# A change to a kernel

A Trainium2 kernel in raw Bass. Each change is traced through the code before it is run; then its result is given, and at the end why.

## The inputs

From the reference program:

~~~python
kernel_name = 'mk_metaformer_d1_conv_nhwc256_r4_46091d'
~~~

The reference program's inputs, by name, type and shape:

~~~text
x: float32 [16, 56, 56, 64]
L0_conv_W_qkv: float32 [64, 192]
L0_conv_W_proj: float32 [64, 64]
L0_conv_b_proj: float32 [64]
L0_conv_W_k: float32 [64, 64]
L0_conv_W_gt: float32 [64, 64]
L0_ffn_gate_w: float32 [64, 8]
L0_ffn_gate_b: float32 [8]
L0_ffn_w1: float32 [8, 64, 256]
L0_ffn_b1: float32 [8, 256]
L0_ffn_w2: float32 [8, 256, 64]
L0_ffn_b2: float32 [8, 64]
~~~

## The kernel

This version passes the check below. Parts that the changes do not touch are left out, as marked.

~~~python
from contextlib import ExitStack
import concourse.bass as bass
from concourse import mybir
F32 = mybir.dt.float32
BF16 = mybir.dt.bfloat16
I32 = mybir.dt.int32
U32 = mybir.dt.uint32
ALU = mybir.AluOpType
ACT = mybir.ActivationFunctionType
AX = mybir.AxisListType.X
B, N, C = 16, 3136, 64
TP = 112
# ... lines 13 to 16 left out
ND = KEEP // 2
NS = ND // TP
NU = ND - R_MERGE
MN = NU + ND
H, HD = 8, C // 8
TOPK = MN // 8
SCALE = float(HD) ** -0.5
QP, QT = 122, 9
MP = QP * QT
SC = MP // 3
E, F = 8, 256
CAP = -(-5 * B * N // (4 * E))
XP, XG = 98, 4
# ... lines 30 to 32 left out
WIN = 8
# ... lines 34 to 37 left out
FMAX = 3.4028234e38
assert NT * TP == N and NS * TP == ND and MP == MN + 1 and NG * XP * XG == CAP
class Chain:
    def __init__(self, eng, sem):
        self.eng, self.sem, self.n = eng, sem, 0
    def then(self, ins):
        self.n += 1
        ins.then_inc(self.sem, 1)
        self.eng.wait_ge(self.sem, self.n)
    def after(self, ins, behind):
        self.n += 1
        ins.then_inc(self.sem, 1)
        if self.n > behind:
            self.eng.wait_ge(self.sem, self.n - behind)
    def all(self):
        if self.n:
            self.eng.wait_ge(self.sem, self.n)
    def clear(self):
        self.eng.sem_clear(self.sem)
        self.n = 0
def apart(eng, k):
    eng.sem_inc(k.passed, 1)
def tensors(nc, ctx):
    def sb(name, shape, dt=F32):
        return ctx.enter_context(nc.sbuf_tensor(name, shape, dt))
# ... lines 63 to 69 left out
def constants(nc, k, d):
    with ExitStack() as ctx:
        sb, ps, sem = tensors(nc, ctx)
# ... lines 73 to 76 left out
        raw = sb("wk_raw", [C, C])
# ... lines 78 to 106 left out
        def _(pe):
            pe.wait_ge(loaded, 16 * 9)
            pe.wait_ge(made, 4)
            pe.transpose(ptr[:, :], raw[:, :], k.ident[0:C, 0:C]).then_inc(turned, 1)
        @block.gpsimd
        def _(pool):
            pool.wait_ge(k.started, 1)
            pool.memset(k.pad[:, :], 1.0).then_inc(made, 1)
# ... lines 115 to 135 left out
            pool.iota(k.slot[:, :, :], pattern=[[0, QT], [1, 2 * WIN]], base=1, channel_multiplier=0, **kw).then_inc(made, 1)
# ... lines 137 to 140 left out
            pool.affine_select(out=k.pad[:, QT - 1:QT], in_=k.pad[:, QT - 1:QT], compare_op=ALU.not_equal,
                               fill=0.0, base=-(QP - 1), pattern=[[0, 1]], channel_multiplier=1).then_inc(made, 1)
            pool.wait_ge(made, 17)
BEHIND = [0, 1, 8, 10, 11, 12, 13, 14, 15, 16]
MARKS = 4
def rank(nc, k, d):
    with ExitStack() as ctx:
        sb, ps, sem = tensors(nc, ctx)
# ... lines 149 to 151 left out
        s1, mean, vs, ve, sd, r0, nt_, rs, sc = (small[:, i, :] for i in range(9))
# ... lines 153 to 164 left out
        ahead = sb("r_ahead", [1, NT])
# ... lines 166 to 191 left out
        def _(sp):
# ... lines 193 to 195 left out
            def body(i, u, first, more):
# ... lines 197 to 201 left out
                sp.dma_start(d.pr[bass.ds(b * NT, NT), :], prT[:, :]).then_inc(prob_stored, 16)
                sp.wait_ge(prob_stored, 16 * b + 16)
                row = d.pr[bass.ds(b * NT, NT), :].rearrange("(a j) p -> a (j p)", a=1)
                sp.dma_start(bcs[u][:, :], row.partition_broadcast(TP)).then_inc(prob_in, 16)
# ... lines 206 to 214 left out
        def _(pe):
            def sums(b, u):
                pe.wait_ge(normed, b + 1)
                for j in range(NT):
                    mm = pe.matmul(pc[0:C, 0:1], xls[u][:, j, :], k.ones[0:TP, 0:1], start=j == 0, stop=j == NT - 1)
                mm.then_inc(summed, 1)
# ... lines 221 to 230 left out
            def spread_max(b, u):
                pe.wait_ge(max_one, b + 1)
                pe.matmul(pc[0:TP, 2:3], k.ones[0:1, 0:TP], col[0:1, 3:4], start=True, stop=True).then_inc(max_all, 1)
            def add_up(b, u):
                pe.wait_ge(sum_one, b + 1)
                pe.matmul(pc[0:TP, 3:4], k.ones[0:TP, 0:TP], col[0:TP, 4:5], start=True, stop=True).then_inc(sum_all, 1)
# ... lines 237 to 240 left out
            def body(i, u, first, more):
# ... lines 242 to 245 left out
                for j in range(NT):
                    if j < NT - 1:
                        pe.wait_ge(compared, (NT - 1) * b + j + 1)
                        apart(pe, k)
                        for m in range(j + 1, NT):
                            mm = pe.matmul(pk[:, m:m + 1], greater[j % MARKS][:, m * TP:(m + 1) * TP], minus[:, :],
                                           start=False, stop=m == NT - 1 and j == NT - 2)
                        mm.then_inc(added, 1)
# ... lines 254 to 274 left out
        def _(dve):
# ... lines 276 to 279 left out
            def centre(b, u):
# ... lines 281 to 283 left out
                dve.tensor_tensor(xc[:, :, :], xt[:, :, :], mean.unsqueeze(2).to_broadcast([TP, NT, C]),
                                  ALU.subtract).then_inc(centred, 1)
# ... lines 286 to 298 left out
            def repeat_gate(b, u):
                dve.wait_ge(gated, b + 1)
                dve.tensor_scalar(gtb[:, :], k.ones[0:C, 0:TP], pc[0:C, 1:2], SCALE, ALU.mult, ALU.mult).then_inc(gtb_made, 1)
            def score(b, u):
                dve.wait_ge(weighted, b + 1)
                dve.wait_ge(normed, b + 1)
                link.then(dve.tensor_tensor(sq[:, :, :], xls[u][:, :, :], pw[:, :].unsqueeze(1).to_broadcast([TP, NT, C]), ALU.mult))
                link.then(dve.tensor_reduce(sc, sq[:, :, :], AX, ALU.add))
                dve.tensor_reduce(col[0:TP, 2:3], sc, AX, ALU.max).then_inc(maxed, 1)
            def largest(b, u):
                dve.wait_ge(max_turned, b + 1)
                dve.tensor_reduce(col[0:1, 3:4], pc[0:1, 16:16 + TP], AX, ALU.max).then_inc(max_one, 1)
            def exponentials(b, u):
# ... lines 312 to 325 left out
                dve.tensor_reduce(col[0:TP, 4:5], e, AX, ALU.add).then_inc(sum_one, 1)
# ... lines 327 to 334 left out
            def body(i, u, first, more):
# ... lines 336 to 338 left out
                for j in range(NT):
                    at, to = j * TP, (j + 1) * TP
# ... lines 341 to 359 left out
                dve.sem_inc(taken, 1)
# ... lines 361 to 369 left out
def count_ahead(dve, link, k, values, own, cnt, junk, tiles):
    n = tiles * TP
    for j in range(tiles):
        at, to = j * TP, (j + 1) * TP
# ... lines 374 to 378 left out
        link.after(dve.scalar_tensor_tensor(out=junk[2][:, 0:TP], in0=values[:, at:to], scalar=own[:, j:j + 1],
                                            in1=k.lower[:, :], op0=ALU.is_equal, op1=ALU.mult,
                                            accum_out=cnt[:, 2, j:j + 1]), 1)
# ... lines 382 to 388 left out
def merge(nc, k, d):
    with ExitStack() as ctx:
        sb, ps, sem = tensors(nc, ctx)
# ... lines 392 to 398 left out
        top = sb("m_top", [TP, NS, WIN])
# ... lines 400 to 436 left out
        def _(sp):
# ... lines 438 to 440 left out
            sp.sem_inc(left, 1)
            def body(b, more):
                sp.wait_ge(mx_out, b + 1)
                sp.dma_start(d.mx[bass.ds(b * NS, NS), :], mxT[:, :]).then_inc(mx_stored, 16)
                sp.wait_ge(mx_stored, 16 * b + 16)
                row = d.mx[bass.ds(b * NS, NS), :].rearrange("(a j) p -> a (j p)", a=1)
                sp.dma_start(bc[:, :], row.partition_broadcast(TP)).then_inc(mx_in, 16)
# ... lines 448 to 460 left out
                sp.sem_inc(left, 1)
# ... lines 462 to 465 left out
        def _(pe):
            pe.wait_ge(ready, 1)
            def guess(b):
                for t in range(QT):
                    mm = pe.matmul(pa[0][0:C, 0, 0:C], qkt[:, 1, t, :], qkt[:, 1, t, :], start=t == 0, stop=t == QT - 1)
                for t in range(QT):
                    mm = pe.matmul(pa[0][0:C, 1, 0:1], qkt[:, 1, t, :], k.ones[0:QP, 0:1], start=t == 0, stop=t == QT - 1)
                mm.then_inc(gram, 1)
                pe.wait_ge(bdiag, b + 1)
                for t in range(QT):
                    mm = pe.matmul(pa[1][0:QP, t // 5, (t % 5) * (C + H):(t % 5 + 1) * (C + H)],
                                   qkT[:, 0, t * QP:(t + 1) * QP], gbd[:, :], start=True, stop=True)
                mm.then_inc(guessed, 1)
            def body(b, first):
                pe.wait_ge(rows_in, 16 * b + 16)
                for i in range(NS):
                    g, j = split(i)
                    mm = pe.transpose(pa[0][:, g, j * TP:(j + 1) * TP], sd[:, i, :], k.ident[0:TP, 0:TP])
                mm.then_inc(rows_turned, 1)
                pe.wait_ge(rows_T, 2 * b + 2)
                apart(pe, k)
                for i in range(NS):
                    for h in range(2):
                        mm = pe.matmul(pa[1 + 2 * h][0:TP, 0, i * C:(i + 1) * C],
                                       sdT[h * C:(h + 1) * C, i * TP:(i + 1) * TP], k.wk[h * C:(h + 1) * C, :],
                                       start=True, stop=True)
                        mm.then_inc(k_made, 1)
                pe.wait_ge(metric, b + 1)
                apart(pe, k)
                for h in range(2):
                    for i in range(NS):
                        g, j = split(i)
                        mm = pe.transpose(pa[2 * h][0:C, g, j * TP:(j + 1) * TP], kq[:, i, h * C:(h + 1) * C],
                                          k.ident[0:TP, 0:TP])
                    mm.then_inc(a_turned, 1)
                pe.wait_ge(a_out, 2 * b + 2)
                pe.wait_ge(b_out, 2 * b + 2)
                for i in range(NS):
                    if i >= 2:
                        pe.wait_ge(sim_out, NS * b + i - 1)
                    for g in range(2):
                        mm = pe.matmul(pa[i % 2 * 2][0:TP, g, 0:ND // 2], aT[:, i * TP:(i + 1) * TP],
                                       bT[:, g * (ND // 2):(g + 1) * (ND // 2)], start=True, stop=True)
                    mm.then_inc(simmed, 1)
# ... lines 510 to 515 left out
                for t in range(NS):
                    for i in range(NS):
                        mm = pe.matmul(pa[0][0:TP, 0, t * (C + 1):(t + 1) * (C + 1)], om[:, i, t * TP:(t + 1) * TP],
                                       src1[:, i, :], start=i == 0, stop=i == NS - 1)
                mm.then_inc(segmented, 1)
                for i in range(NS):
                    mm = pe.matmul(pa[3][0:C, 0, 0:NU], sd[:, i, 0:C], um[:, i, :], start=i == 0, stop=i == NS - 1)
                mm.then_inc(unmerged, 1)
                pe.wait_ge(merged, b + 1)
                apart(pe, k)
                for i in range(NS):
                    g, j = split(i)
                    mm = pe.transpose(pa[2][0:C, g, j * TP:(j + 1) * TP], seg[:, i, 0:C], k.ident[0:TP, 0:TP])
                mm.then_inc(m_turned, 1)
# ... lines 530 to 548 left out
        def _(act):
# ... lines 550 to 552 left out
            def body(b, first):
# ... lines 554 to 581 left out
                act.activation(xmT[:, ND:MN], pa[3][0:C, 0, 0:NU], ACT.Copy).then_inc(xm_out, 1)
# ... lines 583 to 601 left out
        def _(pool):
            with pool.Fori(0, B) as b:
# ... lines 604 to 610 left out
                pool.tensor_tensor(rest[:, :, :], qkT[:, :, :], qkp[0][:, :, :], ALU.subtract).then_inc(cut, 1)
# ... lines 612 to 615 left out
                pool.tensor_tensor(rest[:, :, :], rest[:, :, :], qkp[1][:, :, :], ALU.subtract).then_inc(cut, 1)
# ... lines 617 to 623 left out
        def _(dve):
# ... lines 625 to 632 left out
            def estimate(b):
                dve.wait_ge(guessed, b + 1)
                for g, (t0, t1) in enumerate(((0, 5), (5, QT))):
                    r = pa[1][0:QP, g, 0:(t1 - t0) * (C + H)].rearrange("p (t c) -> p t c", c=C + H)
                    dve.tensor_tensor(prod[:, t0:t1, :], r[:, :, 0:C], qkt[:, 0, t0:t1, :], ALU.mult)
                    last = dve.tensor_scalar(st[:, 3, t0:t1, :], r[:, :, C:C + H], 1.0 / MN, None, ALU.mult)
# ... lines 639 to 648 left out
                dve.tensor_copy(k.stat[:, bass.ds(b * H, H), 0, :], st[:, 0, :, :].rearrange("p t h -> p h t"))
                dve.tensor_scalar(k.stat[:, bass.ds(b * H, H), 1, :], st[:, 2, :, :].rearrange("p t h -> p h t"),
                                  -0.5 * SLOPE, None, ALU.mult).then_inc(free, 1)
            def body(b, first):
                dve.wait_ge(k_sq, b + 1)
                dve.tensor_reduce(nrm[:, 0, :], kq[:, :, :].rearrange("p i (h c) -> p (i h) c", h=2), AX,
# ... lines 655 to 660 left out
                for i in range(NS):
                    dve.wait_ge(sim_out, NS * b + i + 1)
                    apart(dve, k)
                    link.then(dve.max(top[:, i, :], sim[i % 2][:, :]))
                    dve.max_index(ati[:, i, :], top[:, i, :], sim[i % 2][:, :]).then_inc(sim_used, 1)
                mx, at, rho, mg, rp, g0, g1, c1, rc = (small[:, i, :] for i in range(9))
                dve.tensor_copy(mx, top[:, :, 0]).then_inc(maxed, 1)
                dve.wait_ge(sim_used, NS * b + NS)
                link.then(dve.tensor_copy(at, ati[:, :, 0]))
# ... lines 670 to 677 left out
                link.then(dve.tensor_scalar(mg, rho, float(R_MERGE), None, ALU.is_lt))
                link.then(dve.tensor_scalar(rp, rho, float(R_MERGE), None, ALU.subtract))
                for i in range(NS):
                    dve.tensor_scalar(om[:, i, :], k.iota[0:TP, :], at[:, i:i + 1], mg[:, i:i + 1], ALU.is_equal, ALU.mult)
                    last = dve.tensor_scalar(um[:, i, :], k.iota[0:TP, 0:NU], rp[:, i:i + 1], None, ALU.is_equal)
                last.then_inc(onehot, 1)
                link.then(dve.tensor_scalar(g0, rho, float(ND - R_MERGE), None, ALU.add))
                link.then(dve.tensor_tensor(g1, at, g0, ALU.subtract))
                link.then(dve.tensor_tensor(g1, g1, mg, ALU.mult))
                link.then(dve.scalar_tensor_tensor(out=g1, in0=g0, scalar=k.goff[0:TP, :], in1=g1, op0=ALU.add, op1=ALU.add))
                dve.tensor_copy(k.gidx[:, bass.ds(b * NS, NS)], g1)
                link.then(dve.tensor_scalar(k.goff[:, :], k.goff[:, :], float(MP), None, ALU.add))
# ... lines 690 to 698 left out
                apart(dve, k)
                link.clear()
# ... lines 701 to 704 left out
            link.clear()
HEADS = B * H
HP = PARTS * HD
SUMK = PARTS * HP
AUG = SUMK + 2
CHUNKS = 3
CT = QT // CHUNKS
CW = CT * QP
VC = 32
NV = HD + 1
# ... lines 715 to 721 stand in the diff
FIRST_TILES = 5
COUNTS = 3
STEP = (0.9, 0.5)
# ... lines 725 to 731 stand in the diff
        sb, ps, sem = tensors(nc, ctx)
        qs, ks = ([sb(f"a_{x}{p}", [SUMK, MP], BF16) for p in range(2)] for x in ("q", "k"))
        qt, kt = ([sb(f"a_{x}{p}", [AUG, MP], BF16) for p in range(2)] for x in ("qt", "kt"))
        vh = [sb(f"a_v{p}", [QP, QT, VC]) for p in range(2)]
        sc = [sb(f"a_s{p}", [QP, QT, MN]) for p in range(2)]
# ... lines 737 to 743 stand in the diff
        weigh = sb("a_weigh", [QP, QP], BF16)
        aim = sb("a_aim", [QP, QT])
        te = [sb(f"a_te{p}", [QP, QT]) for p in range(2)]
        moved = sb("a_moved", [QP, QT])
        sums = [sb(f"a_sums{r}", [QP, QT]) for r in range(COUNTS - 1)]
        last_sums = [sb(f"a_last_sums{p}", [QP, QT]) for p in range(2)]
        peaks = sb("a_peaks", [QP, 2, QT])
        peak = sb("a_peak", [QP, QT])
        cut = sb("a_cut", [QT, 2, QP], BF16)
        near = sb("a_near", [QP, QT, QUARTERS, WIN])
        rest = sb("a_rest", [QP, QT, QUARTERS * WIN])
# ... lines 755 to 772 stand in the diff
        s_in, t_in = ([sem(f"a_{x}{p}") for p in range(2)] for x in ("s_in", "t_in"))
        block = ctx.enter_context(nc.Block())
        def wait(eng, s, value):
            if not isinstance(value, int) or value > 0:
                eng.wait_ge(s, value)
        def steps(eng, step):
            def alone(s):
# ... lines 780 to 789 stand in the diff
        @block.sync
        def _(sp):
            def operands(h, q_, k_, signal):
                for i in range(PARTS):
                    sp.dma_start(k_[i * HP:(i + 1) * HP, :], d.kT[bass.ds(h * HP, HP), :]).then_inc(signal, 16)
                    part = d.qT[bass.ds(h * HP + i * HD, HD), :].unsqueeze(0).to_broadcast([PARTS, HD, MP])
                    sp.dma_start(q_[i * HP:(i + 1) * HP, :], part).then_inc(signal, 16)
            def step(s, p, old, last, late, now, ahead):
                if not isinstance(s, int) or s + 2 < HEADS:
                    wait(sp, scored, 2 * QT * (s + 1))
                    operands(s + 2, qs[p], ks[p], s_in[p])
                if now:
                    wait(sp, peak_cut, s + 1)
                    dst = d.peak[bass.ds(2 * s, 2), :].rearrange("m (t q) -> t m q", q=QP)
# ... lines 804 to 810 stand in the diff
                if old and p == 0:
                    wait(sp, normed, s - 2)
                    pair = s // 2 - 2
                    cols = H // 2
                    dst = d.o[bass.ds((pair // cols) * MP, MP), bass.ds((pair % cols) * 2 * HD, 2 * HD)]
                    sp.dma_start(dst.rearrange("(t p) c -> p t c", p=QP), osb[:, :, :]).then_inc(o_stored, 16)
            sp.wait_ge(k.started, 2)
            operands(0, qs[0], ks[0], s_in[0])
            steps(sp, step)
# ... lines 820 to 826 stand in the diff
                wait(pe, evacuated, 2 * n - 1)
# ... lines 828 to 833 stand in the diff
                if t == 0 and late:
                    wait(pe, flagged, 2 * s)
                apart(pe, k)
                pe.matmul(psS[0:QP, HALF:2 * HALF], q_, ks[o][:, HALF:2 * HALF], start=True, stop=True)
                pe.matmul(psS[0:QP, 2 * HALF:MN], q_, ks[o][:, 2 * HALF:MN], start=True, stop=True).then_inc(scored, 1)
            def fill(h, q, j):
                n = SLOTS * h + j
# ... lines 841 to 848 stand in the diff
                    out = psT[(q + j) % 2]
# ... lines 850 to 870 stand in the diff
                wait(pe, flagged, 2 * done(s - 1))
                wait(pe, normed, s - 3)
                apart(pe, k)
                for t in range(QT):
                    mm = pe.matmul(psS[0:QP, R_AT + t * NV:R_AT + (t + 1) * NV], oT[t // CT][:, t % CT * QP:(t % CT + 1) * QP],
                                   fold[:, :], start=True, stop=True)
                mm.then_inc(folded, 1)
            def step(s, p, old, last, late, now, ahead):
                o = 1 - p
                if last:
                    for i in range(2):
                        fill(s - 2, p, i)
                if old:
                    turn_back(s)
                for i in range(SLOTS - LATE_SLOTS):
                    if now and i == 2:
                        wait(pe, peaked, s + 1)
                        wait(pe, normed, s - 2)
# ... lines 889 to 907 stand in the diff
        def _(act):
# ... lines 909 to 935 stand in the diff
                            wait(act, aimed, 5 * s + (2 if t == 0 else 3))
# ... lines 937 to 949 stand in the diff
                        if t >= 2:
                            wait(act, counted[0], QT * (s + 1) + t - 1)
                        count(0, junk[0][t % 2], sc[o], t, aim, sums[0])
            steps(act, step)
        @block.vector
        def _(dve):
            link = Chain(dve, k.chain)
            def move(s, p, r, half):
                n = FIRST_TILES if half == 0 else QT
                at = slice(0, n) if half == 0 else slice(FIRST_TILES, QT)
                slope = k.stat[:, bass.ds(s, 1), 1, at].rearrange("p a t -> p (a t)")
                wait(dve, counted[r], QT * s + n)
                link.then(dve.scalar_tensor_tensor(out=moved[:, at], in0=sums[r][:, at], scalar=float(2 * AIM - MN),
                                                   in1=slope, op0=ALU.add, op1=ALU.mult))
# ... lines 964 to 975 stand in the diff
                        mx.then_inc(windowed, 1)
                    else:
                        link.after(mx, 9)
            def order():
                link.all()
                for t in range(QT):
                    link.after(dve.max(cand[:, t, 0:WIN], near[:, t, :, :].rearrange("p g w -> p (g w)")), QT - 1)
                for t in range(QT):
                    link.after(dve.match_replace(rest[:, t, :], cand[:, t, 0:WIN],
                                                 near[:, t, :, :].rearrange("p g w -> p (g w)"), LOWEST), QT - 1)
# ... lines 986 to 994 stand in the diff
                link.then(dve.tensor_tensor(dist, half, tie, ALU.add))
                link.then(dve.tensor_tensor(pick[:, :, :], k.slot[:, :, :], dist.unsqueeze(2).to_broadcast([QP, QT, 2 * WIN]),
# ... lines 997 to 1027 stand in the diff
                                      accum_out=peaks[:, i, t:t + 1]).then_inc(evacuated, 1)
            def normalise(s, p):
                q = 1 - p
                wait(dve, folded, s - 2)
                r = psS[0:QP, R_AT:R_AT + QT * NV].rearrange("p (t c) -> p t c", c=NV)
                link.then(dve.reciprocal(rows[:, :], r[:, :, HD]))
                if q == 0:
                    wait(dve, o_stored, 8 * (s - 3))
                dve.tensor_tensor(osb[:, :, q * HD:(q + 1) * HD], r[:, :, 0:HD],
                                  rows[:, :].unsqueeze(2).to_broadcast([QP, QT, HD]), ALU.mult).then_inc(normed, 1)
            def split_peak(s):
                wait(dve, peak_turned, s + 1)
                wait(dve, peak_stored, 16 * s)
                turned = psS[0:QT, PEAK_AT:PEAK_AT + QP]
                link.then(dve.tensor_scalar(cut[:, 0, :], turned, -1.0, None, ALU.mult))
                dve.scalar_tensor_tensor(out=cut[:, 1, :], in0=turned, scalar=-1.0, in1=cut[:, 0, :], op0=ALU.mult,
                                         op1=ALU.subtract).then_inc(peak_cut, 1)
            def step(s, p, old, last, late, now, ahead):
                o = 1 - p
                l = s - 1
# ... lines 1048 to 1069 stand in the diff
                    search(l, o)
                if ahead:
# ... lines 1072 to 1098 stand in the diff
                apart(dve, k)
            for p in range(2):
# ... lines 1101 to 1108 stand in the diff
            dve.tensor_tensor(fold[:, :], fold[:, :], k.ident[0:CHUNKS * VC, 2 * VC:2 * VC + NV], ALU.add).then_inc(k.started, 1)
            steps(dve, step)
            link.all()
            link.clear()
JB = 4
PB = 8
def project(nc, k, d):
    with ExitStack() as ctx:
        sb, ps, sem = tensors(nc, ctx)
# ... lines 1118 to 1131 left out
        (idx_made, y_turned, y_out, projected, added, squared, varied, rooted, normed, t_turned, t_out,
         logits, shifted, exped, hot, counted, placed, row_made) = (sem("p_" + x) for x in (
             "idx_made", "y_turned", "y_out", "projected", "added", "squared", "varied", "rooted", "normed",
             "t_turned", "t_out", "logits", "shifted", "exped", "hot", "counted", "placed", "row_made"))
# ... lines 1136 to 1139 left out
        def batches(eng, body):
            for u in range(2):
                body(0, u, True, B > 2)
            if B > 4:
                with eng.Fori(1, B // 2 - 1) as i:
# ... lines 1145 to 1150 left out
        def _(sp):
            def load(i, u):
                b = 2 * i + u
                kept = d.xs[bass.ds(b * N, KEEP), :].rearrange("(r two) c -> r two c", two=2)
                sp.dma_start(kept[:, 1, :], d.o[bass.ds(b * MP, ND), :]).then_inc(dst_put[u], 16)
                sp.dma_start(xts[u][:, :, :], d.x[bass.ds(b * N, N), :].rearrange("(j p) c -> p j c", p=TP)).then_inc(x_in[u], 16)
                sp.wait_ge(src_in[u], 16 * NS * (i + 1))
                sp.dma_start(kept[:, 0, :].rearrange("(i p) c -> p i c", p=TP), srcs[u][:, :, :]).then_inc(src_put[u], 16)
            def body(i, u, first, more):
                b = 2 * i + u
                sp.wait_ge(normed, b + 1)
                apart(sp, k)
                sp.dma_start(d.x2[bass.ds(b * N, N), :].rearrange("(j p) c -> p j c", p=TP), x2s[u][:, :, :]).then_inc(stored[u], 16)
# ... lines 1164 to 1208 left out
        def _(pe):
            def turn(src_, turned, out, b):
                for q in range(NJ):
# ... lines 1212 to 1214 left out
                    for j in range(JB):
                        mm = pe.transpose(psT[q % 2][0:C, j * TP:(j + 1) * TP], src_[:, q * JB + j, :], k.ident[0:TP, 0:TP])
                    mm.then_inc(turned, 1)
            pe.wait_ge(row_made, 1)
            def body(i, u, first, more):
# ... lines 1220 to 1223 left out
                for j in range(NT):
                    mm = pe.matmul(psP[:, j // PB, (j % PB) * C:(j % PB + 1) * C], yT[:, j * TP:(j + 1) * TP],
                                   k.wproj[:, :], start=True, stop=True)
                mm.then_inc(projected, 1)
# ... lines 1228 to 1230 left out
                for j in range(NT):
                    mm = pe.matmul(psL[:, j * E:(j + 1) * E], tT[:, j * TP:(j + 1) * TP], k.wgate[:, :], start=True, stop=True)
                mm.then_inc(logits, 1)
# ... lines 1234 to 1236 left out
                pe.matmul(psC[:, 256:256 + NT * E], k.ones[0:TP, 0:TP], ohf, start=True, stop=True).then_inc(counted, 1)
# ... lines 1238 to 1241 left out
        def _(act):
            def body(i, u, first, more):
# ... lines 1244 to 1255 left out
                act.activation(pe_[:, :, :], lg[:, :, :], ACT.Exp).then_inc(exped, 1)
            batches(act, body)
        @block.vector
        def _(dve):
            link = Chain(dve, k.chain)
            dve.memset(yT[C:C + 1, :], 1.0).then_inc(k.chain, 1)
            dve.memset(tT[C:C + 1, :], 1.0).then_inc(row_made, 1)
            dve.wait_ge(k.chain, 1)
# ... lines 1264 to 1268 left out
            def indices(i, u):
                b = 2 * i + u
                dve.tensor_copy(gis[u][:, :], k.gidx[:, bass.ds(b * NS, NS)])
                dve.tensor_copy(ris[u][:, :], k.ranks[:, bass.ds(b * NT, NT)]).then_inc(idx_made, 1)
            for u in range(2):
                indices(0, u)
            def body(i, u, first, more):
# ... lines 1276 to 1291 left out
                dve.tensor_tensor(t[:, :, :], x2[:, :, :], per_token(mean, C), ALU.subtract).then_inc(added, 1)
# ... lines 1293 to 1301 left out
                dve.tensor_tensor(lg[:, :, :], pl, per_token(lm, E), ALU.subtract).then_inc(shifted, 1)
                dve.wait_ge(exped, b + 1)
# ... lines 1304 to 1340 left out
def experts(nc, k, d):
    with ExitStack() as ctx:
        sb, ps, sem = tensors(nc, ctx)
# ... lines 1344 to 1365 left out
        def pairs(eng, body, expert=None):
# ... lines 1367 to 1393 left out
        def _(pool):
# ... lines 1395 to 1399 left out
            with pool.Fori(0, E) as e:
                pool.tensor_copy(w1e[:, :], w1[:, bass.ds(e, 1), :].rearrange("p a f -> p (a f)")).then_inc(copied, 1)
                pool.wait_ge(copied, 3 * e + 1)
                apart(pool, k)
                pool.tensor_copy(w2e[:, :, :], w2[:, bass.ds(e, 1), :, :].rearrange("p a c n -> p (a c) n")).then_inc(copied, 1)
                pool.wait_ge(copied, 3 * e + 2)
                apart(pool, k)
                pool.tensor_copy(b2e[:, :], b2[:, bass.ds(e, 1), :].rearrange("p a n -> p (a n)")).then_inc(copied, 1)
# ... lines 1408 to 1410 left out
        def _(pe):
# ... lines 1412 to 1414 left out
            def body(n):
                for u in range(2):
                    pe.wait_ge(x_in[u], 16 * n + 16)
                    apart(pe, k)
                    for s in range(XG):
                        mm = pe.transpose(psX[u][:, s * XP:(s + 1) * XP], xg[u][:, s, :], k.ident[0:XP, 0:XP])
                    mm.then_inc(turned, 1)
# ... lines 1422 to 1427 left out
                for u in range(2):
# ... lines 1429 to 1431 left out
                    for s in range(XG):
                        at = slice(s * C, (s + 1) * C)
                        for c in range(2):
                            mm = pe.matmul(psY[u][:, at], hT[u][c][:, s * XP:(s + 1) * XP], w2e[:, c, :], start=c == 0, stop=c == 1)
                    mm.then_inc(outed, 1)
# ... lines 1437 to 1463 left out
def combine(nc, k, d):
    with ExitStack() as ctx:
        sb, ps, sem = tensors(nc, ctx)
# ... lines 1467 to 1508 left out
        def _(dve):
            link = Chain(dve, k.chain)
            def index(b, u):
                dve.tensor_copy(wi[u][:, :], k.widx[:, bass.ds(b * NT, NT)]).then_inc(wi_made, 1)
# ... lines 1513 to 1540 left out
def launch_program(nc, d, upto=9, debug=None):
    with ExitStack() as ctx:
        sb, ps, sem = tensors(nc, ctx)
        k = type("Kept", (), {})()
        k.started, k.passed, k.chain = sem("started"), sem("passed"), sem("chain")
        k.ident = sb("ident", [128, 128])
        k.ones = sb("ones", [128, 128])
# ... lines 1548 to 1553 left out
        k.slot = sb("slot", [QP, QT, 2 * WIN])
        k.keepst = sb("keepst", [TP, E, NT])
        k.pad = sb("pad", [QP, QT])
# ... lines 1557 to 1573 left out
        d.pr = nc.dram_tensor("pr", [B * NT, TP], F32).ap()
        d.mx = nc.dram_tensor("mx", [B * NS, TP], F32).ap()
# ... lines 1576 to 1609 left out
~~~

## The check

Each version is built for the chip and then run in the instruction-level simulator with its race detector on. The run must end, and the outputs must be finite and agree with the reference within bounds. A version can fail by a data race, a semaphore race, a deadlock, NaN or inf, wrong values, a read of memory that it has not written, or a refusal by the build. The simulator fills memory that was never written with NaN and refuses most reads of bytes that still belong to an earlier tile.

## Change 1, to the kernel above

~~~diff
--- before.py
+++ after.py
@@ -715,7 +715,10 @@
 PAIRS = [(0, 1), (2, 3), (4, 5), (6, 7), (8,)]
 PER = len(PAIRS)
 SLOTS = CHUNKS * PER
-RING = 3
+RING = 4
+TRIPLES = QT // CHUNKS
+SPENT = [1, 2, 2, 3, 3]
+READY = {1: 0, 2: 1, 4: 2}
 EDGES = [0, 275, 549, 823, MN]
 QUARTERS = len(EDGES) - 1
 HALF = 512
@@ -725,7 +728,9 @@
 DROP = -32768.0
 LOWEST = -1.0e30
 R_AT, PEAK_AT, FLAG_AT = 1104, 1280, 1408
-LATE_SLOTS = 2
+LATE_SLOTS = 3
+AHEAD = 3
+EXP_SPAN = 18
 assert CHUNKS * CT == QT and FLAG_AT + QT <= 1536
 def attend(nc, k, d):
     with ExitStack() as ctx:
@@ -737,7 +742,7 @@
         signs = [sb(f"a_signs{t}", [QP, MN], BF16) for t in range(QT)]
         junk = [[sb(f"a_junk{r}{i}", [QP, MN], BF16) for i in range(2)] for r in range(COUNTS - 1)]
         below = [sb(f"a_below{i}", [QP, MN]) for i in range(3)]
-        drops = [sb(f"a_drops{t}", [QP, MP], BF16) for t in range(QT)]
+        drops = sb("a_drops", [QP, QT, MP], BF16)
         pT = [sb(f"a_pT{i}", [QP, 2, CW]) for i in range(RING)]
         oT = [sb(f"a_oT{c}", [CHUNKS * VC, CW]) for c in range(CHUNKS)]
         fold = sb("a_fold", [CHUNKS * VC, NV])
@@ -755,18 +760,19 @@
         cand = sb("a_cand", [QP, QT, 2 * WIN])
         pick = sb("a_pick", [QP, QT, 2 * WIN])
         kth = sb("a_kth", [QP, QT])
-        tmp = sb("a_tmp", [QP, 6, QT])
-        bad = sb("a_bad", [QP, QT])
+        raw = sb("a_raw", [QP, QT])
+        reach = sb("a_reach", [QP, QT])
+        tmp = sb("a_tmp", [QP, 7, QT])
+        bad = sb("a_bad", [QP, QT + 1])
         flag = sb("a_flag", [1, 1 + QT], I32)
-        anybad = sb("a_anybad", [1, 1])
         rows = sb("a_rows", [QP, QT])
         osb = sb("a_o", [QP, QT, 2 * HD])
         psS = ps("a_psS", [128, 1536])
         psT = [ps(f"a_psT{i}", [QP, 2, 512]) for i in range(2)]
         psO = ps("a_psO", [128, 512])
-        (scored, evacuated, aimed, windowed, flagged, flag_sum, masked, filled, exped, valued, o_out,
+        (scored, evacuated, aimed, windowed, flagged, flag_sum, settled, masked, filled, exped, valued, o_out,
          folded, normed, peaked, peak_turned, peak_cut, peak_stored, o_stored) = (sem("a_" + x) for x in (
-             "scored", "evacuated", "aimed", "windowed", "flagged", "flag_sum", "masked", "filled",
+             "scored", "evacuated", "aimed", "windowed", "flagged", "flag_sum", "settled", "masked", "filled",
              "exped", "valued", "o_out", "folded", "normed", "peaked", "peak_turned", "peak_cut", "peak_stored",
              "o_stored"))
         counted = [sem(f"a_counted{r}") for r in range(COUNTS)]
@@ -780,10 +786,10 @@
                 step(s, s % 2, *(0 <= s - back < HEADS for back in (3, 2, 1, 0, -1)))
             for s in range(-1, 4):
                 alone(s)
-            with eng.Fori(2, HEADS // 2 - 1) as i:
-                for p in range(2):
-                    step(2 * i + p, p, True, True, True, True, True)
-            for s in range(HEADS - 2, HEADS + 3):
+            with eng.Fori(1, HEADS // 4 - 1) as i:
+                for p in range(4):
+                    step(4 * i + p, p % 2, True, True, True, True, True)
+            for s in range(HEADS - 4, HEADS + 3):
                 alone(s)
         def done(heads):
             return min(heads, HEADS) if isinstance(heads, int) else heads
@@ -804,7 +810,7 @@
                     sp.dma_start(dst, cut[:, :, :]).then_inc(peak_stored, 16)
                     wait(sp, filled, SLOTS * (s - 1))
                     operands(s, qt[p], kt[p], t_in[p])
-                    wait(sp, valued, SLOTS * (s - 1))
+                    wait(sp, valued, CHUNKS * TRIPLES * (s - 1))
                     sp.dma_start(vh[p][:, :, 0:HD], d.v[bass.ds(s, 1), :, :].rearrange("h p (t c) -> (h p) t c", c=HD)).then_inc(t_in[p], 16)
                     wait(sp, peak_stored, 16 * (s + 1))
                     sp.dma_start(qt[p][SUMK:AUG, :], d.peak[bass.ds(2 * s, 2), :]).then_inc(t_in[p], 16)
@@ -820,7 +826,7 @@
             sp.wait_ge(o_stored, 16 * (HEADS // 2))
         @block.tensor
         def _(pe):
-            def score(s, o, t, now, late):
+            def score(s, p, o, t, now, late, last):
                 n = QT * (s + 1) + t
                 if t == 0:
                     pe.wait_ge(s_in[o], 16 * PARTS * (s + 3 - o))
@@ -828,6 +834,9 @@
                 apart(pe, k)
                 q_ = qs[o][:, t * QP:(t + 1) * QP]
                 pe.matmul(psS[0:QP, 0:HALF], q_, ks[o][:, 0:HALF], start=True, stop=True).then_inc(scored, 1)
+                if t == 0 and last:
+                    for i in range(SLOTS - LATE_SLOTS + 1, SLOTS):
+                        slot(s - 2, p, i)
                 wait(pe, evacuated, 2 * n)
                 if t == 0 and now:
                     wait(pe, peak_cut, s + 1)
@@ -841,8 +850,9 @@
                 c, m = divmod(j, PER)
                 if j == 0:
                     pe.wait_ge(t_in[q], 8 * (2 * PARTS + 2) * (h - q + 2))
-                if j == 0:
-                    wait(pe, masked, h + 1)
+                    pe.wait_ge(settled, h + 1)
+                if j % PER == 0:
+                    wait(pe, masked, QT * h + CT * (c + 1))
                 wait(pe, exped, n - 1)
                 apart(pe, k)
                 for x, u in enumerate(PAIRS[m]):
@@ -850,21 +860,26 @@
                     pe.matmul(out[:, x, 0:CW], kt[q][:, u * QP:(u + 1) * QP], qt[q][:, c * CW:(c + 1) * CW],
                               start=True, stop=False)
                     for t in range(CT):
-                        mm = pe.matmul(out[:, x, t * QP:(t + 1) * QP], drops[c * CT + t][:, u * QP:(u + 1) * QP],
+                        mm = pe.matmul(out[:, x, t * QP:(t + 1) * QP], drops[:, c * CT + t, u * QP:(u + 1) * QP],
                                        weigh[:, :], start=False, stop=t == CT - 1)
                 mm.then_inc(filled, 1)
-            def values(h, q, j):
-                n = SLOTS * h + j
+            def values(h, q, c, g):
+                last = max(u // 2 for u in range(CHUNKS * g, CHUNKS * (g + 1)))
+                if g == 0:
+                    wait(pe, o_out, CHUNKS * h + c)
+                wait(pe, exped, SLOTS * h + PER * c + last + 1)
+                apart(pe, k)
+                for u in range(CHUNKS * g, CHUNKS * (g + 1)):
+                    at = (u % CHUNKS) * VC
+                    mm = pe.matmul(psO[at:at + VC, 0:CW], vh[q][:, u, :], pT[(PER * c + u // 2) % RING][:, u % 2, :],
+                                   start=g == 0, stop=g == TRIPLES - 1)
+                mm.then_inc(valued, 1)
+            def slot(h, q, j):
                 c, m = divmod(j, PER)
-                if m == 0:
-                    wait(pe, o_out, CHUNKS * h + c)
-                wait(pe, exped, n + 1)
-                apart(pe, k)
-                for x, u in enumerate(PAIRS[m]):
-                    g = u % CHUNKS
-                    mm = pe.matmul(psO[g * VC:(g + 1) * VC, 0:CW], vh[q][:, u, :], pT[j % RING][:, x, :],
-                                   start=u < CHUNKS, stop=u >= QT - CHUNKS)
-                mm.then_inc(valued, 1)
+                if j + 2 < SLOTS:
+                    fill(h, q, j + 2)
+                if m in READY:
+                    values(h, q, c, READY[m])
             def turn_back(s):
                 wait(pe, o_out, CHUNKS * (s - 2))
                 wait(pe, evacuated, 2 * QT * done(s + 1))
@@ -889,19 +904,20 @@
                         apart(pe, k)
                         pe.transpose(psS[0:QT, PEAK_AT:PEAK_AT + QP], peak[:, :], k.ident[0:QP, 0:QP]).then_inc(peak_turned, 1)
                     if last:
-                        values(s - 2, p, i)
-                        if i + 2 < SLOTS:
-                            fill(s - 2, p, i + 2)
+                        slot(s - 2, p, i)
                 if late:
                     wait(pe, flagged, 2 * s - 1)
                     apart(pe, k)
-                    pe.matmul(psS[0:1, FLAG_AT:FLAG_AT + QT], k.ones[0:QP, 0:1], bad[:, :], start=True,
+                    pe.matmul(psS[0:1, FLAG_AT:FLAG_AT + QT + 1], k.ones[0:QP, 0:1], bad[:, :], start=True,
                               stop=True).then_inc(flag_sum, 1)
+                if last:
+                    slot(s - 2, p, SLOTS - LATE_SLOTS)
                 for t in range(QT):
                     if ahead:
-                        score(s, o, t, now, late)
-                    if last and t < LATE_SLOTS:
-                        values(s - 2, p, SLOTS - LATE_SLOTS + t)
+                        score(s, p, o, t, now, late, last)
+                    elif last and t == 0:
+                        for i in range(SLOTS - LATE_SLOTS + 1, SLOTS):
+                            slot(s - 2, p, i)
             pe.wait_ge(k.started, 2)
             steps(pe, step)
         @block.scalar
@@ -909,27 +925,28 @@
             def exponentials(h, q, j):
                 n = SLOTS * h + j
                 w = len(PAIRS[j % PER])
-                wait(act, valued, n - RING + 1)
+                back = j - RING if j >= RING else max(x for x in range(SLOTS) if x % RING == j % RING) - SLOTS
+                wait(act, valued, CHUNKS * TRIPLES * h + TRIPLES * (back // PER) + SPENT[back % PER])
                 wait(act, filled, n + 1)
                 act.activation(pT[j % RING][:, 0:w, :], psT[(q + j) % 2][:, 0:w, 0:CW], ACT.Exp).then_inc(exped, 1)
             def take_out(h, c):
                 wait(act, folded, h)
-                wait(act, valued, SLOTS * h + PER * (c + 1))
+                wait(act, valued, TRIPLES * (CHUNKS * h + c + 1))
                 act.activation(oT[c][:, :], psO[0:CHUNKS * VC, 0:CW], ACT.Copy).then_inc(o_out, 1)
             def count(r, out, s_, t, at, total):
                 act.activation(out[:, :], s_[:, t, :], ACT.Sign, bias=at[:, t:t + 1], scale=-1.0,
                                accum_out=total[:, t:t + 1]).then_inc(counted[r], 1)
             def step(s, p, old, last, late, now, ahead):
                 o = 1 - p
-                if old:
-                    take_out(s - 3, CHUNKS - 1)
                 i = 0
-                for n in range(2 * QT):
-                    while last and i < SLOTS and i * 2 * QT <= n * SLOTS:
+                for n in range(3 * QT):
+                    while last and i < SLOTS and i * EXP_SPAN <= n * SLOTS:
                         if i > PER and i % PER == 1:
                             take_out(s - 2, i // PER - 1)
                         exponentials(s - 2, p, i)
                         i += 1
+                    if last and n == 2 * QT + 2:
+                        take_out(s - 2, CHUNKS - 1)
                     t = n % QT
                     if n < QT and now:
                         if t in (0, FIRST_TILES):
@@ -937,13 +954,12 @@
                         if t >= 2:
                             wait(act, counted[1], QT * s + t - 1)
                         count(1, junk[1][t % 2], sc[p], t, te[p], sums[1])
-                    elif now:
+                    elif QT <= n < 2 * QT and now:
                         if t in (0, FIRST_TILES):
                             wait(act, aimed, 5 * s + (4 if t == 0 else 5))
                         wait(act, windowed, QT * (s - 1) + t + 1)
                         count(2, signs[t], sc[p], t, te[p], last_sums[p])
-                for t in range(QT):
-                    if ahead:
+                    elif n >= 2 * QT and ahead:
                         if t == 0:
                             wait(act, aimed, 5 * s + 6)
                         wait(act, evacuated, 2 * (QT * (s + 1) + t + 1))
@@ -964,12 +980,14 @@
                 dve.scalar_tensor_tensor(out=te[p][:, at], in0=moved[:, at], scalar=STEP[r], in1=(te[p] if r else aim)[:, at],
                                          op0=ALU.mult, op1=ALU.add).then_inc(aimed, 1)
             def window(l, o, t):
+                if t == 0:
+                    wait(dve, aimed, 5 * l + 5)
                 wait(dve, counted[2], QT * l + t + 1)
                 dve.scalar_tensor_tensor(out=below[t % 3][:, :], in0=sc[o][:, t, :], scalar=te[o][:, t:t + 1],
                                          in1=signs[t][:, :], op0=ALU.subtract, op1=ALU.min).then_inc(k.chain, 1)
                 link.n += 1
-            def nearest(t):
-                dve.wait_ge(k.chain, link.n - (t < QT - 1))
+            def nearest(t, behind):
+                dve.wait_ge(k.chain, link.n - behind)
                 for g in range(QUARTERS):
                     mx = dve.max(near[:, t, g, :], below[t % 3][:, EDGES[g]:EDGES[g + 1]])
                     if g == 0:
@@ -986,9 +1004,11 @@
                 for t in range(QT):
                     link.after(dve.max(cand[:, t, WIN:2 * WIN], rest[:, t, :]), QT - 1)
             def search(l, o):
-                half, tie, dist, ends, odd, odder = (tmp[:, i, :] for i in range(6))
+                half, tie, dist, ends, odd, odder, far = (tmp[:, i, :] for i in range(7))
                 link.after(dve.tensor_scalar(half, last_sums[o][:, :], 0.5, TOPK - MN / 2, ALU.mult, ALU.add), 9)
                 link.after(dve.tensor_reduce(ends, near[:, :, :, WIN - 1], AX, ALU.max), 9)
+                link.then(dve.scalar_tensor_tensor(out=reach[:, :], in0=te[o][:, :], scalar=-1.0, in1=te[o][:, :], op0=ALU.mult, op1=ALU.max))
+                link.after(dve.tensor_scalar(reach[:, :], reach[:, :], 1.98, None, ALU.min), 9)
                 link.all()
                 link.after(dve.tensor_scalar(tie, cand[:, :, 0], 0.0, 0.5, ALU.is_ge, ALU.mult), 9)
                 link.then(dve.tensor_scalar(odd, cand[:, :, 1], 0.0, None, ALU.is_ge))
@@ -997,31 +1017,37 @@
                                             ALU.is_equal))
                 link.then(dve.tensor_tensor(pick[:, :, :], pick[:, :, :], cand[:, :, :], ALU.mult))
                 link.then(dve.tensor_reduce(kth[:, :], pick[:, :, :], AX, ALU.add))
+                link.after(dve.tensor_tensor(raw[:, :], te[o][:, :], kth[:, :], ALU.add), 9)
                 link.after(dve.scalar_tensor_tensor(out=odder, in0=kth[:, :], scalar=0.0, in1=odd, op0=ALU.is_ge, op1=ALU.add), 9)
+                link.after(dve.scalar_tensor_tensor(out=far, in0=kth[:, :], scalar=-2.0, in1=reach[:, :], op0=ALU.mult, op1=ALU.is_ge), 9)
                 link.then(dve.tensor_tensor(ends, ends, kth[:, :], ALU.is_gt))
-                link.then(dve.scalar_tensor_tensor(out=odd, in0=kth[:, :], scalar=-0.99, in1=odder, op0=ALU.is_le, op1=ALU.add))
+                link.then(dve.tensor_tensor(odd, far, odder, ALU.add))
                 link.then(dve.tensor_tensor(odder, odd, ends, ALU.add))
-                dve.tensor_tensor(bad[:, :], odder, k.pad[:, :], ALU.mult).then_inc(flagged, 1)
-            def mask_tile(l, o, t):
+                link.then(dve.tensor_tensor(bad[:, 0:QT], odder, k.pad[:, :], ALU.mult))
+                dve.tensor_reduce(bad[:, QT:QT + 1], bad[:, 0:QT], AX, ALU.add).then_inc(flagged, 1)
+            def mask(l, o, t):
                 if t % CT == 0:
                     wait(dve, filled, SLOTS * (l - 1) + PER * (t // CT + 1))
-                return dve.tensor_scalar(drops[t][:, 0:MN], sc[o][:, t, :], te[o][:, t:t + 1], kth[:, t:t + 1],
-                                         ALU.subtract, ALU.is_lt)
-            def slow(l, o, t):
-                link.then(dve.tensor_copy(below[0][:, :], sc[o][:, t, :]))
+                dve.tensor_scalar(drops[:, t, 0:MN], sc[o][:, t, :], raw[:, t:t + 1], None, ALU.is_lt).then_inc(masked, 1)
+            def repair(l, o, t):
+                turn = below[0][:, :], below[1][:, :]
+                row = sc[o][:, bass.ds(t, 1), :].rearrange("p a n -> p (a n)")
+                out = drops[:, bass.ds(t, 1), 0:MN].rearrange("p a n -> p (a n)")
+                top = cand[:, 0, 0:WIN]
+                link.then(dve.tensor_copy(turn[1], row))
+                link.then(dve.max(top, turn[1]))
+                link.then(dve.match_replace(turn[0], top, turn[1], -FMAX))
                 link.clear()
-                with dve.Fori(0, (TOPK - 1) // WIN):
-                    link.then(dve.max(cand[:, t, 0:WIN], below[0][:, :]))
-                    link.then(dve.match_replace(below[1][:, :], cand[:, t, 0:WIN], below[0][:, :], -FMAX))
-                    link.then(dve.tensor_copy(below[0][:, :], below[1][:, :]))
+                with dve.Fori(0, ((TOPK - 1) // WIN - 1) // 2):
+                    for i in range(2):
+                        link.then(dve.max(top, turn[i]))
+                        link.then(dve.match_replace(turn[1 - i], top, turn[i], -FMAX))
                     link.clear()
-                link.then(dve.max(cand[:, t, 0:WIN], below[0][:, :]))
-                link.then(dve.memset(te[o][:, t:t + 1], 0.0))
-                link.then(dve.tensor_copy(kth[:, t:t + 1], cand[:, t, (TOPK - 1) % WIN:(TOPK - 1) % WIN + 1]))
-                link.then(dve.tensor_scalar(drops[t][:, 0:MN], sc[o][:, t, :], te[o][:, t:t + 1], kth[:, t:t + 1],
-                                            ALU.subtract, ALU.is_lt))
+                link.then(dve.max(top, turn[0]))
+                link.then(dve.tensor_scalar(out, row, cand[:, 0, (TOPK - 1) % WIN:(TOPK - 1) % WIN + 1], None, ALU.is_lt))
                 link.clear()
             def evacuate(s, o, t):
+                wait(dve, masked, QT * (s - 1) + t + 1)
                 for i, (a, b) in enumerate(((0, HALF), (HALF, MN))):
                     wait(dve, scored, 2 * (QT * (s + 1) + t) + i + 1)
                     dve.tensor_scalar(sc[o][:, t, a:b], psS[0:QP, a:b], 1.0, None, ALU.mult, ALU.max,
@@ -1048,22 +1074,21 @@
                 link.all()
                 link.clear()
                 if late:
-                    wait(dve, aimed, 5 * s)
                     window(l, o, 0)
                 for t in range(QT):
                     if late:
                         if t < QT - 1:
                             window(l, o, t + 1)
-                        nearest(t)
+                        nearest(t, t < QT - 1)
                     if now and t == 0:
                         move(s, p, 0, 1)
                     if old and t == 2:
                         normalise(s, p)
+                    if now and t == 3:
+                        split_peak(s)
                     if now and t == 4:
-                        split_peak(s)
-                    if now and t == 3:
                         move(s, p, 1, 0)
-                    if now and t == 6:
+                    if now and t == 7:
                         move(s, p, 1, 1)
                 if late:
                     order()
@@ -1072,27 +1097,27 @@
                     stat = k.stat[:, bass.ds(s + 1, 1), 0, :].rearrange("p a t -> p (a t)")
                     dve.tensor_copy(aim[:, :], stat).then_inc(aimed, 1)
                 if late:
-                    for t in range(QT):
-                        link.after(mask_tile(l, o, t), 9)
-                    wait(dve, flag_sum, s)
-                    sums_ = psS[0:1, FLAG_AT:FLAG_AT + QT]
-                    link.then(dve.tensor_copy(flag[:, 1:QT + 1], sums_))
-                    dve.tensor_reduce(anybad[:, :], sums_, AX, ALU.add).then_inc(flagged, 1)
+                    for t in range(AHEAD):
+                        mask(l, o, t)
+                        if t == AHEAD - 2:
+                            wait(dve, flag_sum, s)
+                            dve.tensor_copy(flag[:, :], psS[0:1, FLAG_AT:FLAG_AT + QT + 1]).then_inc(flagged, 1)
                     wait(dve, flagged, 2 * s)
-                    link.then(dve.tensor_copy(flag[:, 0:1], anybad[:, :]))
-                    with dve.If(dve.value_load(flag[0:1, 0:1]) > 0):
-                        link.clear()
-                        for t in range(QT):
-                            with dve.If(dve.value_load(flag[0:1, t + 1:t + 2]) > 0):
-                                slow(l, o, t)
-                            link.clear()
+                    apart(dve, k)
+                    link.all()
                     link.clear()
-                    dve.sem_inc(masked, 1)
+                    with dve.If(dve.value_load(flag[0:1, QT:QT + 1]) > 0):
+                        with dve.Fori(0, QT) as t:
+                            with dve.If(dve.value_load(flag[0:1, bass.ds(t, 1)]) > 0):
+                                repair(l, o, t)
+                    dve.sem_inc(settled, 1)
                 for t in range(QT):
                     if ahead:
                         if t == QT - 1:
                             move(s + 1, o, 0, 0)
                         evacuate(s, o, t)
+                    if late and t + AHEAD < QT:
+                        mask(l, o, t + AHEAD)
                 if ahead:
                     wait(dve, evacuated, 2 * QT * (s + 2))
                     dve.tensor_tensor(peak[:, :], peaks[:, 0, :], peaks[:, 1, :], ALU.max).then_inc(peaked, 1)
@@ -1101,8 +1126,7 @@
                 link.then(dve.memset(vh[p][:, :, :], 0.0))
                 link.then(dve.memset(vh[p][:, :, HD:NV], 1.0))
                 link.then(dve.memset(kt[p][64:AUG, :], 1.0))
-            for t in range(QT):
-                dve.memset(drops[t][:, MN:MP], 1.0)
+            dve.memset(drops[:, :, MN:MP], 1.0)
             link.then(dve.memset(bad[:, :], 0.0))
             link.then(dve.tensor_scalar(weigh[:, :], k.ident[0:QP, 0:QP], DROP, None, ALU.mult))
             link.then(dve.tensor_tensor(fold[:, :], k.ident[0:CHUNKS * VC, 0:NV], k.ident[0:CHUNKS * VC, VC:VC + NV], ALU.add))
~~~

### Trace

1. Hunks in order.
- Constants: RING 4, TRIPLES, SPENT, READY, LATE_SLOTS 3, AHEAD 3, EXP_SPAN 18.
- Allocations: one `drops` tensor, a fourth `pT`, new `raw`, `reach`, a seventh row of `tmp`, `bad` with QT+1 columns, semaphore `settled`.
- `steps`: loop over four heads per trip.
- SP: the `vh` reload waits on `valued` in new units.
- PE: slots 13 and 14 inside score tile 0, `fill` waits on `settled` and `masked`, `values` by triples, flag matmul one column wider.
- ACT: `exponentials` wait, `take_out`, merged loop of 27 trips.
- DVE: `window`, `search` (`raw`, `far`, sum of `bad`), `mask`, `repair`, `evacuate` wait, flag path, masks interleaved with evacuation.

2. Constants: CT=3, CW=366, PER=5, SLOTS=15, HEADS=128, MN=1097, TOPK=137. The extra `pT` is 2*366*4 = 2928 bytes per partition, the other additions about 100 bytes. Some allocations are left out, so the total cannot be formed. `FLAG_AT + QT + 1` = 1418, inside the 1536 columns and inside the third bank (1024 to 1535).

3. Loop: alone -1..3, then i=1..30 gives s=4..123, then 124..130. Every s occurs once. The parity passed is `p % 2`, the same as s%2, since 4i is even.

4. Is a `pT` slot reused too early? Exponential j waits for the consumer of j-4.
- j=4: back 0, `valued` 9h+1, the triple u=0..2, which reads pair 0.
- j=5: back 1, SPENT 2, because u=3 belongs to g=1.
- j=14: back 10, 9h+6+1.
- j=0: the largest x with x%4==0 is 12, back -3, so 9h-3+SPENT[2] = 9h-1 = 9(h-1)+6+2, which is pair 12 of the previous head.

All match the reads `pT[(PER*c+u//2) % RING]`. Closed.

5. Does PE deadlock against ACT? `values` g=0 needs `exped` 2 within the chunk and runs in slot m=1; g=1 needs 3 and runs in m=2; g=2 needs 5 and runs in m=4. `fill` j+2 is issued before it in the same slot. Exponential 14 is issued at n=17 (14*18=252 <= 255) and needs `valued` 9h+7, which comes from slot 11. `take_out` of chunk 2 at n=20 needs `valued` 9h+9, issued inside score tile 0 before the remaining matmuls. ACT trips 18 and 19 need evacuations 0 and 1, which follow those matmuls. No cycle.

6. `psO`: g=0 starts three groups at partitions 0, 32 and 64, separate quadrants. By the Trainium skill's PSUM page, `first_mm` clears only the quadrants written, so the three groups do not disturb each other. Chunk reuse waits `o_out` CHUNKS*h+c. Closed.

7. `masked`: nine increments per head. `fill` waits 9h+3(c+1), with the masks of h made in step h+1. `evacuate(s,o,t)` waits 9(s-1)+t+1. Masks 0..2 are issued before evacuation, mask 3 after evacuation 0, mask 8 after evacuation 5, so DVE never waits on an unissued mask. Mask 6 waits `filled` 15(l-1)+15. Fill 14 comes in slot 12, before the scores, so it is reachable.

8. Flags: `search` fills `bad[:, 0:QT]` and its sum, `flagged` becomes 2s-1, PE sums ten columns, and the DVE copy makes 2s. `flag[0, t]` is tile t and `flag[0, QT]` the total. Both reads follow `wait(dve, flagged, 2*s)`. Closed.

9. `repair` arithmetic: one removal before the loop, (17-1)//2 = 8 trips of two, so 17 removals of 8 = 136. The last `max` reads `turn[0]`, and index 136%8=0 is rank 137. The buffers alternate correctly. Each link is waited before its clear.

10. Which tiles may `repair` write, and against which readers? `dve.Fori(0, QT) as t` covers tiles 0..8 and writes `drops[:, bass.ds(t, 1), 0:MN]`. `drops` has one copy for all heads. In step s, l=s-1, and PE still fills head s-2=l-1 from it. DVE waits before this point:
- `mask(l,o,0)` waits `filled` 15(l-1)+5, only chunk 0. Masks 1 and 2 add no wait, since t%CT is not 0.
- `flag_sum` s comes from the flag matmul, issued after slots 0..11, which contain fills up to 13.

Fill 14 is in `slot(s - 2, p, SLOTS - LATE_SLOTS)`, issued after that matmul. It has c=2, m=4, u=8 and reads `drops[:, 6..8, 976:1098]`. It also waits `exped` 15h+13, so it can be late. Does any other DVE wait before `repair` cover it? The waits of `search` are on the chain, and `flagged` 2s is the DVE's own increment. None covers `filled` 15(l-1)+15; that wait is in mask 6, after the repair. The removed code ran `mask_tile` for all nine tiles, including the wait for chunk 2, before `slow`. So for a flagged tile 6, 7 or 8 the DVE write over columns 976..1096 and the PE read of the previous head's mask are unordered.

11. A second question on the same block: does a repaired tile keep its mask? `mask(l, o, t + AHEAD)` for tiles 3..8 runs after the repair and writes the same `drops[:, t, 0:MN]` from `raw`. `repair` leaves `raw`, `te` and `kth` alone, where `slow` had rewritten `te` and `kth`. So a repaired tile 3..8 returns to the threshold that was judged bad. The values stay finite, but too many or too few keys are kept in the bad rows.

12. Do flags occur? `bad` is set, among other cases, if the pick finds nothing (`kth` 0, when the count misses the window of 16), if a quarter's eighth candidate lies above `kth`, or if `far` holds, meaning |te|, capped at 1.98, is at most twice the distance. There are 128 heads of 1097 real rows, about 140000, and one bad row flags its tile. The quarter condition alone needs eight of roughly ten neighbours in one quarter, at odds of some thousandths or less per row. Flags are therefore expected across the run, about a third of them in tiles 6 to 8, though the printed lines cannot prove it for these inputs.

13. Remaining places. `raw` is te plus the picked difference `kth`; `far` flags the cases where the subtraction need not be exact, and its link is covered by the later `link.then`. `bad` is rewritten only after `flag_sum` of the previous head. `sc[o]` is read by masks before evacuation by the `masked` wait. The `vh` reload waits 9(s-1), all values of head s-2. These close.

14. Weighing: the slot, ring and semaphore counts hold. Two faults sit behind the flagged path: the unordered write of `drops` tiles 6..8 against fill 14, met first in time, and the later overwriting of repaired tiles 3..8. Both need a flag, and the second may change outputs only slightly. If no suitable tile is flagged, the version passes. The forecast is a data race on `drops`, with wrong values as the next candidate.

Verdict before the run: it fails with a data race (chance of passing: 36 in 100).

### Result

The version failed with a data race.

~~~text
RaceCondition: Single-core race (core 0)
WRITE(a_drops) without proper synchronization with prior op READ(a_drops) which is PE instruction #13973, but this WRITE is only synchronized with PE instructions through #13971.
Prior Instruction I-8238 :  PE Matmult out=[dt.float32@a_psT1_set:[[1024, 122], [1, 122]]] in=[dt.bfloat16@a_weigh_set:[[122, 122], [1, 122]], dt.bfloat16@a_drops_set+7564:[[9882, 122], [1, 122]]] start_tensor_calc=False stop_tensor_calc=False tile_size=(128, 128) tile_position=(0, 0) 
Current Instruction I-14415 : DVE TensorScalarPtr out=[dt.bfloat16@a_drops_set:R[DVE_tmp_14413][[9882, 122], [1, 1097]]] in=[dt.float32@a_s0_set:R[DVE_tmp_14383][[9873, 122], [1, 1097]], dt.float32@a_cand_set:[[144, 122], [1, 1]]] op0=AluOpType.is_lt reverse0=False op1=AluOpType.bypass reverse1=False apply_transpose=False is_tensor_scalar_addr=False is_scalar_tensor_tensor=False is_tensor_tensor_scan=False negate_second_output=False  update:S[chain]++1
~~~

## Trying a fix

Step 10 holds: 7564 = 6*1098 + 976 is fill 14's read of tile 6 at `u` = 8, PE #13973, one wait short at I-14415, the final `tensor_scalar` of `repair`. The patch also cures step 11 by storing the repaired threshold in `raw`.

~~~diff
--- before.py
+++ after.py
@@ -1045,4 +1045,5 @@
                     link.clear()
                 link.then(dve.max(top, turn[0]))
+                link.then(dve.tensor_copy(raw[:, bass.ds(t, 1)], cand[:, 0, (TOPK - 1) % WIN:(TOPK - 1) % WIN + 1]))
                 link.then(dve.tensor_scalar(out, row, cand[:, 0, (TOPK - 1) % WIN:(TOPK - 1) % WIN + 1], None, ALU.is_lt))
                 link.clear()
@@ -1108,4 +1109,5 @@
                     link.clear()
                     with dve.If(dve.value_load(flag[0:1, QT:QT + 1]) > 0):
+                        wait(dve, filled, SLOTS * l)
                         with dve.Fori(0, QT) as t:
                             with dve.If(dve.value_load(flag[0:1, bass.ds(t, 1)]) > 0):
~~~

`filled` at SLOTS*l counts fill 14 of head l-1, so every old read of `drops` precedes a repair. That fill needs `exped` 15h+13 but no mask or settlement of head l, so no cycle appears. Later masks compare with the copied rank-137 value and reproduce the repaired tile. The copy is waited before the chain is cleared. A fault behind this first flagged tile, or in the left-out lines, remains the main risk. Chance of passing: 80 in 100.

The patched version passed the check.

The run confirms that the patched version passes, though it was not run on a chip. The patch cures the race. The copy into `raw` was not tested alone. Repairs give up their overlap with `fill` 14, even for tiles 0 to 5; the wait could instead stand before the final write in `repair`. "This first flagged tile" is unproven: the message shows a racing write, and earlier tiles may have been repaired without a race.

## Why change 1 failed

The rule is from the Trainium skill's overview: the engines run independently, and unsynchronised access to the same memory is a real hazard. Before the change, all nine `mask_tile` calls ran ahead of `slow`, so their wait for chunk 2 protected the rewrite, and no later mask could overwrite it.

A chip could give head s-2 the next head's mask. The long chain of `max` and `match_replace` before the write makes that unlikely in time, but orders nothing. Not run.

The trace in hindsight. Steps 10 and 11 hold, and step 10 decided the result.

Step 12 rested on a guess about how often rows are flagged. The result settles that `repair` ran and its write met the read. How many tiles were flagged stays open.

Step 11's second fault is real in the failing version. The patched version does not have it, since the later masks compare with the threshold that `repair` stores. Whether it alone would break the bounds is not run.

To carry over. When a masking loop is split so that a rare data-dependent branch runs before its later tiles, list the waits that the moved tiles carried, and check that, for every tile the branch can write, each one or some other ordering still puts the old reads before the write. Check also that the later tiles do not overwrite what the branch repaired with a different mask.
